# A change to a kernel

A Trainium2 kernel in Tile. Each change is traced through the code before it is run; then its result is given, and at the end why.

## The kernel

This version passes the check below. Parts that the changes do not touch are left out, as marked.

~~~python
from contextlib import ExitStack
import concourse.bass as bass
import concourse.tile as tile
from concourse import mybir
from concourse.masks import make_identity
from concourse._compat import with_exitstack
FP = mybir.dt.float32
I32 = mybir.dt.int32
AF = mybir.ActivationFunctionType
ALU = mybir.AluOpType
AX = mybir.AxisListType
ET = mybir.EngineType
DRAM = bass.MemoryType.DRAM
PSUM = bass.MemoryType.PSUM
P = 128
T = 512
NT = T // P
C = 384
CT = C // P
WIDTHS = (
    376, 352, 336, 320, 320, 312, 304, 296, 296, 296, 288, 280, 280, 280, 272, 272,
    272, 264, 264, 264, 256, 256, 248, 248, 248, 240, 240, 240, 232, 232, 224, 224,
)
EPS = 1e-5
# ... lines 25 to 42 left out
):
    nc = tc.nc
    B, S, H = x.shape
    N = B * S
    DI = init_h.shape[0]
    E, _, I = rgate_w.shape
    KH = H // P
    NJ = DI // P
    NI = I // P
    NTILE = N // P
    NCHUNK = N // T
    CPS = S // T
    assert len(WIDTHS) == E and max(WIDTHS) <= C and list(WIDTHS) == sorted(WIDTHS, reverse=True)
    KOV = -(-(N - WIDTHS[-1]) // C)
    least = [sum(w + 1 for w in WIDTHS[E - m :]) for m in range(1, E + 1)]
    MAXOV = max(m + 1 + (N - n) // C for m, n in enumerate(least) if n <= N)
    NCOL = (E + MAXOV) * CT
    xf = x.rearrange("b s h -> (b s) h")
    of = out.rearrange("b s h -> (b s) h")
    const = ctx.enter_context(tc.tile_pool(name="const", bufs=1))
    dram = ctx.enter_context(tc.tile_pool(name="dram", bufs=1, space=DRAM))
    rec1 = dram.tile([N + 1, H], FP, name="rec1")
    rec2 = dram.tile([N + 1, 3 * H], FP, name="rec2")
    def work(name):
        return pools["work"].tile([P, 512], FP, tag="w", name=name)
    pools = {}
    ident = const.tile([P, P], FP, name="ident")
    make_identity(nc, ident)
    ones = const.tile([P, P], FP, name="ones")
    nc.vector.memset(ones, 1.0)
    upper = const.tile([P, P], FP, name="upper")
# ... lines 74 to 77 left out
    def iota(name, n, step, base, cm=0):
        ti = const.tile([P, n], I32, name=name + "_i", tag="iota_i")
        nc.gpsimd.iota(ti, pattern=[[step, n]], base=base, channel_multiplier=cm)
        tf = const.tile([P, n], FP, name=name)
        nc.vector.tensor_copy(tf, ti)
        return tf
    NIO = max(NCOL, P)
# ... lines 85 to 87 left out
    wid = const.tile([P, E], FP, name="wid")
# ... lines 89 to 91 left out
    mhalf = const.tile([P, NT], FP, name="mhalf")
    nc.vector.memset(mhalf, -0.5)
    gw = const.tile([P, KH, E], FP, name="gw")
    nc.sync.dma_start(out=gw, in_=gate_w.rearrange("(k p) e -> p k e", p=P))
    b2b = const.tile([P, H], FP, name="b2b")
    nc.sync.dma_start(out=b2b, in_=b2.unsqueeze(0).to_broadcast([P, H]))
    carry = const.tile([P, NJ], FP, name="carry")
    rank = const.tile([P, NTILE], FP, name="rank")
    emax = const.tile([P, NTILE], FP, name="emax")
    idx = const.tile([P, NCOL], I32, name="idx")
    ovexp = const.tile([P, MAXOV], I32, name="ovexp")
    nov = const.tile([P, 1], I32, name="nov")
    eid = const.tile([P, E], I32, name="eid")
    def expert(where):
        e = nc.values_load(
            where, engines=[ET.SP], min_val=0, max_val=E - 1,
            skip_runtime_bounds_check_because="the numbers of experts, or a count of them, clamped",
        )
        return [w[bass.ds(e, 1)].rearrange("o a b -> (o a) b") for w in (rgate_w, rup_w, rdown_w)]
    class Chunk:
        def __init__(self, alloc, alloc_w, name, cols, width, w_src):
            self.alloc, self.alloc_w, self.name, self.w_src = alloc, alloc_w, name, w_src
            self.width = width
            self.tiles = [
                (t, min(P, width - t * P), cols[t]) for t in range(-(-width // P))
            ]
        def weights(self):
            self.wt = []
            for tag, src, k in zip("gud", self.w_src(), (KH, KH, NI)):
                w = self.alloc_w([P, KH * I], f"{self.name}_w{tag}")
                w = w.rearrange("p (k f) -> p k f", k=k)
                nc.sync.dma_start(out=w, in_=src.rearrange("(k p) f -> p k f", p=P))
                self.wt.append(w)
        def _gather(self, rec, width, tag):
            rows = []
            for t, n, col in self.tiles:
                r = self.alloc([P, width], tag, f"{self.name}_{tag}_{t}")
                nc.gpsimd.indirect_dma_start(
                    out=r[:n, :], out_offset=None, in_=rec[:, :],
                    in_offset=bass.IndirectOffsetOnAxis(ap=col[:n, :], axis=0),
                )
                rows.append(r)
            return rows
        def gather_in(self):
            self.xs = self._gather(rec1, H, "xs")
        def gather_rest(self):
            self.rest = self._gather(rec2, 3 * H, "rest")
        def transpose(self, t):
            if t >= len(self.tiles):
                return
            n = self.tiles[t][1]
            if t == 0:
                self.xsT = self.alloc([P, KH, C], "xsT", f"{self.name}_xsT")
            ps = work(f"{self.name}_tp{t}")
            for k in range(KH):
                nc.tensor.transpose(
                    ps[:, k * P : k * P + n], self.xs[t][:n, k * P : (k + 1) * P], ident[:n, :n]
                )
            nc.vector.tensor_copy(
                self.xsT[:, :, t * P : t * P + n],
                ps.rearrange("p (k q) -> p k q", k=KH)[:, :, :n],
            )
        def compute(self, between):
            wg, wu, wd = self.wt
            xsT, alloc, name, W = self.xsT, self.alloc, self.name, self.width
            accs = [pools["acc"].tile([P, H], FP, tag="acc", name=f"{name}_acc{m}") for m in range(KH)]
            def down(j, h):
                for m in range(KH):
                    nc.tensor.matmul(
                        accs[m][:, :W], lhsT=wd[:, j, m * P : (m + 1) * P], rhs=h[:, :W],
                        start=(j == 0), stop=(j == NI - 1),
                    )
            last = None
            for j in range(NI):
                g = work(f"{name}_g{j}")
                u = work(f"{name}_u{j}")
                for o, w in ((g, wg), (u, wu)):
                    for k in range(KH):
                        nc.tensor.matmul(
                            o[:, :W], lhsT=w[:, k, j * P : (j + 1) * P], rhs=xsT[:, k, :W],
                            start=(k == 0), stop=(k == KH - 1),
# ... lines 173 to 177 left out
                nc.vector.tensor_tensor(h[:, :W], sig[:, :W], u[:, :W], ALU.mult)
                if last is not None:
                    down(*last)
                last = (j, h)
# ... lines 182 to 185 left out
            for m in range(KH):
                nc.scalar.copy(self.yT[:, m, :W], accs[m][:, :W])
        def finish(self, t):
            if t >= len(self.tiles):
                return
            _, n, col = self.tiles[t]
            name, alloc, r = self.name, self.alloc, self.rest[t]
            ps = work(f"{name}_tb{t}")
            for m in range(KH):
                nc.tensor.transpose(
                    ps[:n, m * P : (m + 1) * P], self.yT[:, m, t * P : t * P + n], ident
                )
            z = alloc([P, H], "z", f"{name}_z{t}")
            nc.vector.tensor_tensor(z[:n, :], ps[:n, :], r[:n, 2 * H :], ALU.add)
            s = alloc([P, H], "s", f"{name}_s{t}")
            nc.scalar.activation(s[:n, :], z[:n, :], AF.Sigmoid)
            nc.vector.tensor_tensor(z[:n, :], z[:n, :], s[:n, :], ALU.mult)
            nc.vector.tensor_tensor(z[:n, :], z[:n, :], r[:n, H : 2 * H], ALU.mult)
            nc.vector.tensor_tensor(z[:n, :], z[:n, :], r[:n, :H], ALU.add)
            nc.gpsimd.indirect_dma_start(
                out=of[:, :], out_offset=bass.IndirectOffsetOnAxis(ap=col[:n, :], axis=0),
                in_=z[:n, :], in_offset=None, bounds_check=N - 1, oob_is_err=False,
            )
    NW = 7
    turn = iter(range(3 * E))
    def alloc_w(shape, name):
        i = next(turn) % NW
        return pools["wa" if i < 4 else "wb"].tile(shape, FP, tag=f"w{i}", name=name)
    def alloc2(shape, tag, name):
        bufs = {"xs": 2 * CT, "xsT": 2, "sig": 2, "h": 3, "z": 3, "s": 2, "yT": 2, "rest": CT + 1}
        pool = pools["in" if tag in ("xs", "xsT") else "by"]
        return pool.tile(shape, FP, tag=tag, name=name, bufs=bufs[tag])
    chunks = [
        Chunk(
            alloc2, alloc_w, f"e{e}", [idx[:, e * CT + t : e * CT + t + 1] for t in range(CT)],
            WIDTHS[e], lambda e=e: expert(eid[0:1, e : e + 1]),
        )
        for e in range(E)
    ]
    KINDS = "fihgu"
    NP = DI // (2 * P)
    JC = NP * len(KINDS)
    SC = 7 * JC
    NJOB = NCHUNK * JC
    HT = T // 2
    KQ = KH // 2
    cols = {
        "f": (W1, DI), "i": (W1, 2 * DI), "h": (W1, 0), "g": (sgate_w, 0), "u": (sup_w, 0),
    }
    sdram = [dram.tile([P, 4 * KQ * P], FP, name=f"sdram{q}") for q in range(JC)]
    c1 = ExitStack()
    wd = c1.enter_context(tc.tile_pool(name="wd", bufs=1))
    hp = c1.enter_context(tc.tile_pool(name="hp", bufs=11))
    xp = c1.enter_context(tc.tile_pool(name="xp", bufs=6))
    op = c1.enter_context(tc.tile_pool(name="op", bufs=2))
    sm = c1.enter_context(tc.tile_pool(name="sm", bufs=2))
    one = c1.enter_context(tc.tile_pool(name="one", bufs=1))
    ps_u = c1.enter_context(tc.tile_pool(name="ps_u", bufs=1, space=PSUM))
    pools["work"] = c1.enter_context(tc.tile_pool(name="ps_p", bufs=1, space=PSUM))
    cj = ExitStack()
    jp = cj.enter_context(tc.tile_pool(name="jp", bufs=2, side="right"))
    ps_b = cj.enter_context(tc.tile_pool(name="ps_b", bufs=3, space=PSUM, side="right"))
    ps_c = cj.enter_context(tc.tile_pool(name="ps_c", bufs=2, space=PSUM, side="right"))
    ps_a = cj.enter_context(tc.tile_pool(name="ps_a", bufs=1, space=PSUM, side="right"))
    now = 0
    steps = {}
    def at(slot, what, *args):
        assert slot >= now
        steps.setdefault(slot, []).append(lambda: what(*args))
    xnTs = {}
    class Prep:
        def __init__(self, c):
            self.c = c
            self.xs = {}
        def load(self, t):
            i = self.c * NT + t
            x_t = xp.tile([P, H], FP, tag="x", name=f"x{i}")
            nc.sync.dma_start(out=x_t, in_=xf[i * P : (i + 1) * P, :])
            self.xs[t] = x_t
        def stats(self, t):
            i = self.c * NT + t
            if t == 0:
                self.mv = sm.tile([P, NT, 2], FP, tag="mv", name=f"mv{self.c}")
            st = sm.tile([P, 6], FP, tag="st", name=f"st{i}")
            nc.vector.bn_stats(st, self.xs[t])
            nc.vector.bn_aggr(self.mv[:, t, :], st)
            nc.sync.dma_start(out=rec2[i * P : (i + 1) * P, :H], in_=self.xs[t])
            if t == NT - 1:
                self.rs = sm.tile([P, NT], FP, tag="rs", name=f"rs{self.c}")
                nc.vector.tensor_scalar(self.rs, self.mv[:, :, 1], EPS, None, ALU.add)
                nc.gpsimd.tensor_tensor(self.rs, self.rs, mhalf, ALU.pow)
        def normal(self, t):
            nc.vector.tensor_scalar(
                self.xs[t], self.xs[t], self.mv[:, t, 0:1], self.rs[:, t : t + 1],
                ALU.subtract, ALU.mult,
            )
        def transpose(self, t):
            if t == 0:
                xnTs[self.c] = jp.tile([P, KH, T], FP, tag="xnT", name=f"xnT{self.c}")
            tp = work(f"tp{self.c * NT + t}")
            for k in range(KH):
                nc.tensor.transpose(
                    tp[:, k * P : (k + 1) * P], self.xs[t][:, k * P : (k + 1) * P], ident
                )
            nc.scalar.copy(
                xnTs[self.c][:, :, t * P : (t + 1) * P],
                tp.rearrange("p (k q) -> p k q", k=KH),
            )
        def router(self):
            lgp = work(f"lgp{self.c}")
            for k in range(KH):
                nc.tensor.matmul(
                    lgp[:E, :], lhsT=gw[:, k, :], rhs=xnTs[self.c][:, k, :],
                    start=(k == 0), stop=(k == KH - 1),
                )
            self.lgT = xp.tile([E, T], FP, tag="x", name=f"lgT{self.c}")
            nc.scalar.copy(self.lgT, lgp[:E, :])
        def logits(self):
            self.ps = work(f"lgt{self.c}")
            for t in range(NT):
                nc.tensor.transpose(
                    self.ps[:, t * E : (t + 1) * E], self.lgT[:, t * P : (t + 1) * P],
                    ident[:E, :E],
                )
        def choose(self):
            c = self.c
            lg = self.ps[:, : NT * E].rearrange("p (t e) -> p t e", t=NT)
            self.top = top = sm.tile([P, NT], FP, tag="top", name=f"top{c}")
            nc.vector.tensor_reduce(top, lg, AX.X, ALU.max)
            oh = sm.tile([P, NT, E], FP, tag="oh", name=f"oh{c}")
            nc.vector.tensor_tensor(
                oh, lg, top.unsqueeze(2).to_broadcast([P, NT, E]), ALU.is_equal
            )
            nc.vector.tensor_tensor(
                oh, oh, desc.unsqueeze(1).to_broadcast([P, NT, E]), ALU.mult
            )
            nc.vector.tensor_reduce(emax[:, c * NT : (c + 1) * NT], oh, AX.X, ALU.max)
        def score(self):
            self.sc = sm.tile([P, NT], FP, tag="sc", name=f"sc{self.c}")
            nc.scalar.activation(self.sc, self.top, AF.Sigmoid)
        def scale(self, t):
            i = self.c * NT + t
            xn = self.xs.pop(t)
            nc.vector.tensor_scalar(xn, xn, self.sc[:, t : t + 1], None, ALU.mult)
            at(now + 2, lambda: nc.sync.dma_start(out=rec1[i * P : (i + 1) * P, :], in_=xn))
        def plan(self, g):
            for t in range(NT):
                at(g + 2 + 2 * t, self.load, t)
                at(g + (12, 14, 17, 19)[t], self.stats, t)
                at(g + (47, 49, 52, 54)[t], self.normal, t)
                at(g + (51, 53, 56, 58)[t], self.transpose, t)
                at(g + (116, 118, 121, 123)[t], self.scale, t)
            at(g + 66, self.router)
            at(g + 78, self.logits)
            at(g + 81, self.choose)
            at(g + 108, self.score)
    first = Prep(0)
    for t in range(NT):
        first.load(t)
    vrow = const.tile([4 * NJ, P], FP, name="vrow")
    nc.sync.dma_start(out=vrow[0 : 3 * NJ, :], in_=b1.rearrange("(c p) -> c p", p=P))
    nc.sync.dma_start(out=vrow[3 * NJ :, :], in_=init_h.rearrange("(c p) -> c p", p=P))
    natural = {}
    def load(n):
        q = n % JC
        src, base = cols[KINDS[q % 5]]
        base += q // 5 * 2 * P
        w = natural[n] = jp.tile([P, KH, 2 * P], FP, tag="nat", name=f"nat{n}", bufs=4)
        nc.sync.dma_start(
            out=w, in_=src[:, base : base + 2 * P].rearrange("(k p) f -> p k f", p=P)
        )
    for n in range(3):
        load(n)
    zrow = op.tile([1, H], FP, tag="o", name="zrow")
    nc.vector.memset(zrow, 0.0)
    nc.gpsimd.dma_start(out=rec1[N : N + 1, :], in_=zrow)
    for q in range(3):
        nc.gpsimd.dma_start(out=rec2[N : N + 1, q * H : (q + 1) * H], in_=zrow)
    w2, sd = (wd.tile([P, NJ, H], FP, name=nm) for nm in ("w2", "sd"))
    def load_out(w, src):
        nc.sync.dma_start(out=w, in_=src.rearrange("(k p) f -> p k f", p=P))
    def blocks(n):
        w = natural[n]
        return [w[:, k : k + KQ, m : m + P] for m in (0, P) for k in (0, KQ)]
    sums = {}
    def sum_tile(n):
        sums[n] = jp.tile([P, 4, KQ, P], FP, tag="sums", name=f"sums{n}", bufs=3)
    def combine(n, q):
        if q == 0:
            sum_tile(n)
        s = sums[n]
        A11, A12, A21, A22 = blocks(n)
        if q == 0:
            nc.gpsimd.tensor_tensor(s[:, 0], A21, A22, ALU.add)
        elif q == 1:
            nc.vector.tensor_tensor(s[:, 1], s[:, 0], A11, ALU.subtract)
        elif q == 3:
            nc.vector.tensor_tensor(s[:, 3], A12, s[:, 1], ALU.subtract)
        else:
            nc.gpsimd.tensor_tensor(s[:, 2], A11, A21, ALU.subtract)
    def save(n):
        nc.sync.dma_start(
            out=sdram[n % JC][:, :], in_=sums[n].rearrange("p s k f -> p (s k f)")
        )
    def fetch(n):
        sum_tile(n)
        nc.sync.dma_start(
            out=sums[n].rearrange("p s k f -> p (s k f)"), in_=sdram[n % JC][:, :]
        )
    for n in range(NJOB):
        if n >= 3:
            at(7 * (n - 2) + 2, load, n)
        if n >= 2 * JC:
            at(7 * (n - 2) + 4, fetch, n)
        elif n:
            for q, s in ((0, 1), (1, 3), (3, 4), (2, 5)):
                at(7 * (n - 1) + s, combine, n, q)
        if n // JC == 1:
            at(7 * n, save, n)
    for slot, w, src in ((30, w2, W2), (60, sd, sdown_w)):
        at(slot, load_out, w, src)
    tsum = {}
    def t_sum(c, q):
        b = xnTs[c]
        B11, B12, B21, B22 = (
            b[:, k : k + KQ, m : m + HT] for k in (0, KQ) for m in (0, HT)
        )
        o = jp.tile([P, KQ, HT], FP, tag=f"t{q}", name=f"t{q}_{c}", bufs=1)
        l, r = {
            1: lambda: (B12, B11), 2: lambda: (B22, tsum[c, 1]),
            3: lambda: (B22, B12), 4: lambda: (B21, tsum[c, 2]),
        }[q]()
        nc.vector.tensor_tensor(o, l, r, ALU.subtract)
        tsum[c, q] = o
    for c in range(1, NCHUNK):
        for q, s in ((1, -5), (2, -2), (3, 3), (4, 8)):
            at(SC * c + s, t_sum, c, q)
    outs, banks = {}, {}
    def multiply(name, n):
        c, q = divmod(n, JC)
        p, kind = q // 5, KINDS[q % 5]
        A11, A12, A21, A22 = blocks(n)
        S = sums.get(n)
        b = xnTs[c]
        def B(k, m):
            return b[:, k * KQ : (k + 1) * KQ, m * HT : (m + 1) * HT]
        lhs, rhs, bank = {
            "P1": lambda: (A11, B(0, 0), "b"),
            "P2": lambda: (A12, B(1, 0), "a"),
            "P3": lambda: (S[:, 3], B(1, 1), "c"),
            "P4": lambda: (A22, tsum[c, 4], "b"),
            "P5": lambda: (S[:, 0], tsum[c, 1], "c"),
            "P6": lambda: (S[:, 1], tsum[c, 2], "b"),
            "P7": lambda: (S[:, 2], tsum[c, 3], "b"),
        }[name]()
        new = name in ("P1", "P2", "P5")
        if new:
            pool = {"a": ps_a, "b": ps_b, "c": ps_c}[bank]
            banks[n, bank] = pool.tile([P, 512], FP, tag=bank, name=f"{bank}{n}")
        ps = banks[n, bank][:, :HT]
        for k in range(KQ):
            nc.tensor.matmul(
                ps, lhsT=lhs[:, k, :], rhs=rhs[:, k, :],
                start=(new and k == 0), stop=(k == KQ - 1),
                skip_group_check=True,
            )
        def part(tag, bufs):
            o = jp.tile([P, HT], FP, tag=tag, name=f"{tag}{n}", bufs=bufs)
            outs[n, tag] = o
            return o
        def evict(o, block):
            if block is None or kind in "gu":
                nc.scalar.copy(o, ps)
            else:
                g = "hfi".index(kind)
                col = g * NJ + 2 * p + block
                nc.scalar.activation(o, ps, AF.Identity, bias=vec[:, col : col + 1])
        if name == "P1":
            outs[n] = jp.tile([P, 2, T], FP, tag="out", name=f"{kind}{c}_{p}", bufs=7)
            evict(part("p1", 2), 0)
            return
        o = outs[n]
        if name == "P2":
            nc.vector.tensor_tensor(o[:, 0, :HT], ps, outs.pop((n, "p1")), ALU.add)
        elif name == "P5":
            evict(part("p5", 3), None)
        elif name == "P6":
            evict(part("u2", 2), 0)
        elif name == "P3":
            nc.vector.tensor_tensor(o[:, 0, HT:], ps, outs.pop((n, "u2")), ALU.add)
        elif name == "P7":
            u3 = part("u3", 1)
            evict(u3, 1)
            nc.gpsimd.tensor_tensor(o[:, 1, HT:], outs.pop((n, "u3")), outs.pop((n, "p5")), ALU.add)
        elif name == "P4":
            evict(o[:, 1, :HT], 1)
            natural.pop(n)
    ORDER = (("P1", 0), ("P4", 2), ("P5", 0), ("P7", 1), ("P2", 0), ("P6", 0), ("P3", 0))
    rnn_h, ffn_h = {}, {}
    class Cell:
        def __init__(self, c, p, s):
            self.c, self.p, self.s = c, p, s
        def tmp(self, tag, bufs=2):
            return jp.tile([P, T], FP, tag=tag, name=f"{tag}{self.c}_{2 * self.p + self.s}", bufs=bufs)
        def low(self):
            n = JC * self.c + 5 * self.p
            self.f, self.i, self.h = (outs[n + q][:, self.s, :] for q in range(3))
            self.m = self.tmp("m")
            nc.vector.scalar_tensor_tensor(self.m, self.f, 0.0, self.i, ALU.min, ALU.min)
        def less(self):
            for v in (self.f, self.i):
                nc.gpsimd.tensor_tensor(v, self.m, v, ALU.subtract)
        def exp(self, v):
            v = getattr(self, v)
            nc.scalar.activation(v, v, AF.Exp)
        def weigh(self):
            for v in (self.i, self.f):
                nc.gpsimd.tensor_tensor(v, self.m, v, ALU.add)
        def negative(self):
            self.e = self.tmp("e")
            nc.scalar.activation(self.e, self.h, AF.Relu, scale=-1.0)
        def half(self):
            nc.scalar.activation(self.e, self.e, AF.Exp, scale=-1.0, bias=ln_half[:, 0:1])
        def value(self):
            nc.vector.scalar_tensor_tensor(self.h, self.h, 0.0, self.e, ALU.max, ALU.add)
        def total(self):
            self.d = self.tmp("d", 1)
            nc.vector.tensor_tensor(self.d, self.i, self.f, ALU.add)
        def spread(self):
            d, a, b = self.d, self.i, self.f
            nc.vector.scalar_tensor_tensor(d, self.e, 0.5, d, ALU.add, ALU.mult)
            nc.vector.scalar_tensor_tensor(a, self.e, 0.5, a, ALU.add, ALU.mult)
            nc.vector.tensor_tensor(b, b, self.h, ALU.mult)
        def invert(self):
            nc.vector.reciprocal(self.d, self.d)
        def divide(self, v):
            v = getattr(self, v)
            nc.vector.tensor_tensor(v, v, self.d, ALU.mult)
        def scan(self):
            c, p, s = self.c, self.p, self.s
            j = 2 * p + s
            if s == 0:
                rnn_h[c, p] = hp.tile([P, 2, T], FP, tag="h", name=f"h{c}_{p}")
            h = rnn_h[c, p][:, s, :]
            start = ginit if c % CPS == 0 else carry
            nc.vector.tensor_tensor_scan(
                h, self.i, self.f, start[:, j : j + 1], ALU.mult, ALU.add
            )
            if (c + 1) % CPS:
                nc.vector.tensor_copy(carry[:, j : j + 1], h[:, T - 1 : T])
        def plan(self, g):
            for slot, what in zip(
                ((15, 16, 18, 19, 20, 21, 22, 23, 24, 25, 26, 27, 30, 31, 32),
                 (24, 25, 28, 29, 30, 31, 31, 32, 34, 35, 36, 37, 40, 41, 42))[self.s],
                (self.low, self.less, (self.exp, "m"), (self.exp, "f"), (self.exp, "i"),
                 self.weigh, self.negative, self.half, self.value, self.total, self.spread,
                 self.invert, (self.divide, "i"), (self.divide, "f"), self.scan),
            ):
                at(g + slot, *(what if isinstance(what, tuple) else (what,)))
    class Hidden:
        def __init__(self, c, p):
            self.c, self.p = c, p
            self.n = JC * c + 5 * p + 3
        def sigmoid(self, s):
            if s == 0:
                self.sig = jp.tile([P, 2, T], FP, tag="sig", name=f"ssig{self.c}_{self.p}", bufs=1)
            nc.scalar.activation(self.sig[:, s, :], outs[self.n][:, s, :], AF.Sigmoid)
        def silu(self):
            nc.vector.tensor_tensor(self.sig, self.sig, outs[self.n], ALU.mult)
        def up(self):
            h = hp.tile([P, 2, T], FP, tag="h", name=f"sh{self.c}_{self.p}")
            nc.vector.tensor_tensor(h, self.sig, outs[self.n + 1], ALU.mult)
            ffn_h[self.c, self.p] = h
        def plan(self, g):
            at(g + 37, self.sigmoid, 0)
            at(g + 38, self.sigmoid, 1)
            at(g + 43, self.silu)
            at(g + 45, self.up)
    for c in range(NCHUNK):
        if c + 1 < NCHUNK:
            Prep(c + 1).plan(SC * c)
        for p in range(NP):
            g = SC * c + 7 * 5 * p
            Cell(c, p, 0).plan(g)
            Cell(c, p, 1).plan(g)
            Hidden(c, p).plan(g)
    def put_out(i, half, o, bias):
        if bias is not None:
            nc.gpsimd.tensor_tensor(o, o, bias, ALU.add)
        at(now + 2, lambda: nc.sync.dma_start(
            out=rec2[i * P : (i + 1) * P, (half + 1) * H : (half + 2) * H], in_=o
        ))
    def project_out():
        for c in range(NCHUNK):
            for half, (w, hs, bias) in enumerate(((w2, rnn_h, b2b), (sd, ffn_h, None))):
                for t in range(NT):
                    i = c * NT + t
                    acc = ps_u.tile([P, H], FP, tag="u", name=f"acc{half}_{i}")
                    for j in range(NJ):
                        nc.tensor.matmul(
                            acc, lhsT=hs[c, j // 2][:, j % 2, t * P : (t + 1) * P],
                            rhs=w[:, j, :], start=(j == 0), stop=(j == NJ - 1),
                        )
                        if j == NJ - 1:
                            o = op.tile([P, H], FP, tag="o", name=f"o{half}_{i}")
                            nc.scalar.copy(o, acc)
                            at(now + 1, put_out, i, half, o, bias)
                        yield
    class Dispatch:
        G = 16
        def big(self, shape, name):
            return xp.tile(shape, FP, tag="x", name=name)
        def bc(self, ap, n):
            return ap.unsqueeze(2).to_broadcast([P, ap.shape[1], n])
        def rep(self, ap, n):
            return ap.unsqueeze(1).to_broadcast([P, n, ap.shape[1]])
        run = None
        oos = []
        def ranks(self, q):
            G = self.G
# ... lines 606 to 610 left out
            prev = self.big([P, G, E], f"prev{q}")
            if self.run is None:
                nc.vector.memset(prev[:, 0, :], 0.0)
            else:
                nc.vector.tensor_copy(prev[:, 0, :], self.run)
            for i in range(1, G):
# ... lines 617 to 619 left out
            self.run = sm.tile([P, E], FP, name=f"run{q}", tag="run")
            nc.vector.tensor_tensor(self.run, prev[:, G - 1, :], oh[:, G - 1, :], ALU.add)
            ps = work(f"bef{q}")
            nc.tensor.matmul(
                ps, lhsT=upper, rhs=oh.rearrange("p t e -> p (t e)"), start=True, stop=False
            )
            nc.tensor.matmul(
                ps, lhsT=ones, rhs=prev.rearrange("p t e -> p (t e)"), start=False, stop=True
            )
            nc.vector.tensor_tensor(
                prev, ps.rearrange("p (t e) -> p t e", t=G), oh, ALU.mult
            )
            nc.vector.tensor_reduce(rank[:, q : q + G], prev, AX.X, ALU.add)
        def places(self):
            one, bc, rep, big = self.one, self.bc, self.rep, self.big
            ps = work("cps")
            nc.tensor.matmul(ps[:, :E], lhsT=ones, rhs=self.run, start=True, stop=True)
            self.cnt = cnt = one.tile([P, E], FP, name="cnt")
            nc.vector.tensor_copy(cnt, ps[:, :E])
            key = one.tile([P, E], FP, name="key")
            nc.vector.scalar_tensor_tensor(key, cnt, float(E), desc, ALU.mult, ALU.add)
            self.pos = pos = one.tile([P, E], FP, name="pos")
            self.we = one.tile([P, E], FP, name="we")
            ee = one.tile([P, E], FP, name="ee")
            HE = E // 2
# ... lines 645 to 659 left out
        def further(self):
            one, bc, rep, big = self.one, self.bc, self.rep, self.big
            rest = one.tile([P, E], FP, name="left")
            nc.vector.tensor_tensor(rest, self.cnt, self.we, ALU.subtract)
            extra = one.tile([P, E], FP, name="extra")
            HE = E // 2
# ... lines 666 to 669 left out
            incl = one.tile([P, E], FP, name="incl")
            nc.vector.tensor_tensor_scan(incl, ones[:, :E], extra, 0.0, ALU.mult, ALU.add)
            nc.vector.tensor_copy(nov, incl[:, E - 1 : E])
            oe = one.tile([P, MAXOV], FP, name="oe")
            HO = MAXOV // 2
# ... lines 675 to 680 left out
            self.far = far = one.tile([P, E], FP, name="far")
# ... lines 682 to 684 left out
            self.near = near = one.tile([P, E], FP, name="near")
            nc.vector.scalar_tensor_tensor(near, self.pos, 512.0, self.we, ALU.mult, ALU.add)
        def slots(self):
            bc, rep, big, one, G = self.bc, self.rep, self.big, self.one, self.G
            near = one.tile([P, NTILE], FP, name="nears")
            far = one.tile([P, NTILE], FP, name="fars")
# ... lines 691 to 697 left out
            def integer(name, src, op, by):
                i = one.tile([P, NTILE], I32, name=name + "_i", tag="int", bufs=2)
                nc.vector.tensor_scalar(i, src, by, None, op)
                f = one.tile([P, NTILE], FP, name=name)
                nc.vector.tensor_copy(f, i)
                return f
            both = one.tile([P, NTILE], I32, name="both")
# ... lines 705 to 713 left out
            slot = one.tile([P, NTILE], I32, name="slot")
            nc.vector.tensor_copy(slot, far)
            self.col = integer("col", slot, ALU.logical_shift_right, 7)
            self.lo = integer("lo", slot, ALU.bitwise_and, P - 1)
        def row(self, i):
            oo = self.big([P, P + NCOL], f"oo{i}")
            nc.vector.tensor_scalar(
                oo[:, :P], iot[:, :P], self.lo[:, i : i + 1], None, ALU.is_equal
            )
            nc.vector.tensor_scalar(
                oo[:, P:], iot[:, :NCOL], self.col[:, i : i + 1], tokm[:, i : i + 1],
                ALU.is_equal, ALU.mult,
            )
            self.oos.append(oo)
        def enter(self, i):
            if i == 0:
                self.tab = work("tab")
            oo = self.oos.pop(0)
            nc.tensor.matmul(
                self.tab[:, :NCOL], lhsT=oo[:, :P], rhs=oo[:, P:],
                start=(i == 0), stop=(i == NTILE - 1),
            )
            if i == NTILE - 1:
                nc.vector.tensor_scalar(idx, self.tab[:, :NCOL], float(N), None, ALU.add)
    for t in range(NT):
        first.stats(t)
    for t in range(NT):
        first.normal(t)
        first.transpose(t)
    vps = work("vps")
    nc.tensor.transpose(vps[:, : 4 * NJ], vrow, ident[: 4 * NJ, : 4 * NJ])
    vec = const.tile([P, 4 * NJ], FP, name="vec")
    nc.vector.tensor_copy(vec, vps[:, : 4 * NJ])
    bias_h, bias_f, bias_i = (vec[:, g * NJ : (g + 1) * NJ] for g in range(3))
    h0 = vec[:, 3 * NJ :]
    ginit = const.tile([P, NJ], FP, name="ginit")
    ge = const.tile([P, NJ], FP, name="ge")
    nc.vector.tensor_scalar(ge, h0, 0.0, None, ALU.min)
    nc.scalar.activation(ge, ge, AF.Exp)
    nc.vector.tensor_scalar(ginit, ge, 1.0, None, ALU.add)
    nc.vector.reciprocal(ginit, ginit)
    nc.vector.tensor_tensor(ge, ge, ginit, ALU.mult)
    nc.vector.scalar_tensor_tensor(ginit, h0, 0.0, ge, ALU.max, ALU.add)
    ln_half = const.tile([P, 1], FP, name="ln_half")
    nc.vector.memset(ln_half, -0.6931471805599453)
    for q in (0, 1, 3, 2):
        combine(0, q)
    for q in range(1, 5):
        t_sum(0, q)
    at(2, first.router)
    at(6, first.logits)
    at(9, first.choose)
    at(38, first.score)
    for t in range(NT):
        at(43 + t, first.scale, t)
    d = Dispatch()
    d.one = one
    GC = d.G // NT
    for q in range(NCHUNK // GC - 1):
        at(SC * GC * (q + 1) - 13, d.ranks, q)
    last = SC * (NCHUNK - 1)
    for slot, what in (
        (12, lambda: d.ranks(NCHUNK // GC - 1)), (18, d.places), (47, d.further), (53, d.slots),
    ):
        at(last + slot, what)
    early = 24
    for i in range(early):
        slot = last + (82 + i // 2 if i < 12 else 114 + (i - 12) // 2)
        at(slot, d.row, i)
        at(slot + 3, d.enter, i)
    fill = project_out()
    LAG = SC + 12
    END = SC * NCHUNK + 12
    filled = 0
    for now in range(END):
        name, back = ORDER[now % 7]
        n = now // 7 - back
        if 0 <= n < NJOB:
            multiply(name, n)
        for step in steps.pop(now, ()):
            step()
        while filled < (now + 1 - LAG) * 2 * NT * NJ // SC:
            next(fill)
            filled += 1
    cj.close()
    c2 = ExitStack()
    pools["wa"] = c2.enter_context(
        tc.tile_pool(name="wa", bufs=1, side="right", reuse_waits="tile")
    )
    pools["in"] = c2.enter_context(
        tc.tile_pool(name="in2", bufs=2, side="right", reuse_waits="tile")
    )
    ps_w = ctx.enter_context(
        tc.tile_pool(name="ps_w", bufs=4, space=PSUM, side="right", reuse_waits="tile")
    )
    chunks[0].weights()
    rows, entered = early, early
    for k, _ in enumerate(fill):
        now += 1
        for step in steps.pop(now, ()):
            step()
        while rows < NTILE and rows < entered + 4:
            d.row(rows)
            rows += 1
        if k >= 2 and entered < NTILE:
            d.enter(entered)
            entered += 1
            if entered == NTILE:
                pools["work"] = ps_w
                chunks[0].gather_in()
        t = k - (2 * NT * NJ - 1 - CT)
        if 0 <= t < CT:
            chunks[0].transpose(t)
    while steps:
        now += 1
        for step in steps.pop(now, ()):
            step()
    c1.close()
    pools["acc"] = ctx.enter_context(
        tc.tile_pool(name="ps_acc", bufs=4, space=PSUM, reuse_waits="tile")
    )
    with ExitStack() as c3:
        pools["wb"] = c3.enter_context(tc.tile_pool(name="wb", bufs=1, reuse_waits="tile"))
        pools["by"] = c3.enter_context(tc.tile_pool(name="by", bufs=2, reuse_waits="tile"))
        chunks[1].weights()
        chunks[1].gather_in()
        for e, chunk in enumerate(chunks):
            chunk.gather_rest()
            between = {j: [] for j in range(NI)}
            for t in range(CT):
                if e:
                    between[1 + t].append(lambda t=t: chunks[e - 1].finish(t))
                if e + 1 < E:
                    between[4 + t].append(lambda t=t: chunks[e + 1].transpose(t))
            if e + 2 < E:
                between[6] += [chunks[e + 2].weights, chunks[e + 2].gather_in]
            chunk.compute(between)
        for t in range(CT):
            chunks[-1].finish(t)
    c2.close()
    with tc.tile_pool(name="wo", bufs=3) as wo, tc.tile_pool(name="so", bufs=3) as so:
# ... lines 855 to 858 left out
        with tc.For_i(0, n, 1) as i:
            ci = so.tile([P, CT], I32, tag="ci", name="ci")
            nc.vector.tensor_copy(ci, idx[:, bass.ds(i * CT + E * CT, CT)])
            def alloc(shape, tag, name):
                return so.tile(shape, FP, tag=tag, name=name)
            chunk = Chunk(
                alloc, lambda shape, name: wo.tile(shape, FP, tag="w", name=name), "ov", [ci[:, t : t + 1] for t in range(CT)], C,
                lambda: expert(ovexp[0:1, bass.ds(i, 1)]),
            )
            chunk.weights()
# ... lines 869 to 875 left out
_INS = [
# ... lines 877 to 880 left out
_OUTS = [((8, 1024, 512), "float32")]
def kernel(**inputs):
# ... lines 883 to 889 left out
    for name in _INS:
        a = _np.ascontiguousarray(inputs[name])
        arrays[f"in_{name}_dram"] = a
        args.append(nc.dram_tensor(f"in_{name}_dram", a.shape, _mybir.dt.from_np(a.dtype), kind="ExternalInput").ap())
    for i, (shape, dtype) in enumerate(_OUTS):
        dt = _mybir.dt.from_np(_np.dtype(dtype))
        args.append(nc.dram_tensor(f"out_{i}_dram", shape, dt, kind="ExternalOutput").ap())
# ... lines 897 to 902 left out
~~~

## The check

Each version is built for the chip and then run in the instruction-level simulator with its race detector on. The run must end, and the outputs must be finite and agree with the reference within bounds. A version can fail by a data race, a semaphore race, a deadlock, NaN or inf, wrong values, a read of memory that it has not written, or a refusal by the build. The simulator fills memory that was never written with NaN and refuses most reads of bytes that still belong to an earlier tile. Tile gives a tile its slot at its first write; tiles of one tag take their slots in the order in which the code first writes them, while other ready work may be reordered; a deadlock over slots is found when the kernel is built.

## Change 1, to the kernel above

~~~diff
--- before.py
+++ after.py
@@ -190,6 +190,7 @@
                 return
             _, n, col = self.tiles[t]
             name, alloc, r = self.name, self.alloc, self.rest[t]
+            nc.vector.tensor_tensor(r[:n, H : 2 * H], r[:n, H : 2 * H], b2b[:n, :], ALU.add)
             ps = work(f"{name}_tb{t}")
             for m in range(KH):
                 nc.tensor.transpose(
@@ -234,10 +235,9 @@
     }
     sdram = [dram.tile([P, 4 * KQ * P], FP, name=f"sdram{q}") for q in range(JC)]
     c1 = ExitStack()
-    wd = c1.enter_context(tc.tile_pool(name="wd", bufs=1))
-    hp = c1.enter_context(tc.tile_pool(name="hp", bufs=11))
-    xp = c1.enter_context(tc.tile_pool(name="xp", bufs=6))
-    op = c1.enter_context(tc.tile_pool(name="op", bufs=2))
+    hp = c1.enter_context(tc.tile_pool(name="hp", bufs=10))
+    xp = c1.enter_context(tc.tile_pool(name="xp", bufs=5))
+    op = c1.enter_context(tc.tile_pool(name="op", bufs=1))
     sm = c1.enter_context(tc.tile_pool(name="sm", bufs=2))
     one = c1.enter_context(tc.tile_pool(name="one", bufs=1))
     ps_u = c1.enter_context(tc.tile_pool(name="ps_u", bufs=1, space=PSUM))
@@ -245,8 +245,7 @@
     cj = ExitStack()
     jp = cj.enter_context(tc.tile_pool(name="jp", bufs=2, side="right"))
     ps_b = cj.enter_context(tc.tile_pool(name="ps_b", bufs=3, space=PSUM, side="right"))
-    ps_c = cj.enter_context(tc.tile_pool(name="ps_c", bufs=2, space=PSUM, side="right"))
-    ps_a = cj.enter_context(tc.tile_pool(name="ps_a", bufs=1, space=PSUM, side="right"))
+    ps_x = cj.enter_context(tc.tile_pool(name="ps_x", bufs=1, space=PSUM, side="right"))
     now = 0
     steps = {}
     def at(slot, what, *args):
@@ -356,14 +355,11 @@
         )
     for n in range(3):
         load(n)
-    zrow = op.tile([1, H], FP, tag="o", name="zrow")
+    zrow = op.tile([1, H], FP, tag="o", name="zrow", bufs=4)
     nc.vector.memset(zrow, 0.0)
     nc.gpsimd.dma_start(out=rec1[N : N + 1, :], in_=zrow)
     for q in range(3):
         nc.gpsimd.dma_start(out=rec2[N : N + 1, q * H : (q + 1) * H], in_=zrow)
-    w2, sd = (wd.tile([P, NJ, H], FP, name=nm) for nm in ("w2", "sd"))
-    def load_out(w, src):
-        nc.sync.dma_start(out=w, in_=src.rearrange("(k p) f -> p k f", p=P))
     def blocks(n):
         w = natural[n]
         return [w[:, k : k + KQ, m : m + P] for m in (0, P) for k in (0, KQ)]
@@ -402,8 +398,6 @@
                 at(7 * (n - 1) + s, combine, n, q)
         if n // JC == 1:
             at(7 * n, save, n)
-    for slot, w, src in ((30, w2, W2), (60, sd, sdown_w)):
-        at(slot, load_out, w, src)
     tsum = {}
     def t_sum(c, q):
         b = xnTs[c]
@@ -440,8 +434,11 @@
         }[name]()
         new = name in ("P1", "P2", "P5")
         if new:
-            pool = {"a": ps_a, "b": ps_b, "c": ps_c}[bank]
-            banks[n, bank] = pool.tile([P, 512], FP, tag=bank, name=f"{bank}{n}")
+            if bank == "b":
+                ps = ps_b.tile([P, 512], FP, tag="b", name=f"b{n}")
+            else:
+                ps = ps_x.tile([P, 512], FP, tag=f"x{(n + (bank == 'a')) % 2}", name=f"{bank}{n}")
+            banks[n, bank] = ps
         ps = banks[n, bank][:, :HT]
         for k in range(KQ):
             nc.tensor.matmul(
@@ -569,28 +566,127 @@
             Cell(c, p, 0).plan(g)
             Cell(c, p, 1).plan(g)
             Hidden(c, p).plan(g)
-    def put_out(i, half, o, bias):
-        if bias is not None:
-            nc.gpsimd.tensor_tensor(o, o, bias, ALU.add)
-        at(now + 2, lambda: nc.sync.dma_start(
+    HC = H // 2
+    UNIT = ("P1", "P2", "P6", "P5", "P7", "P3", "P4")
+    tdram = {}
+    def out_block(half, k, m):
+        w = (W2, sdown_w)[half].rearrange("(q k p) f -> p q k f", k=2, p=P)
+        return w[:, :, k, m * HC : (m + 1) * HC]
+    def out_tile(name):
+        return op.tile([P, NP, HC], FP, tag="wo", name=name, bufs=3)
+    def out_load(half):
+        blks = []
+        for k in range(2):
+            for m in range(2):
+                w = hp.tile([P, NP, HC], FP, tag="h", name=f"wo{half}_{k}{m}")
+                nc.sync.dma_start(out=w, in_=out_block(half, k, m))
+                blks.append(w)
+        out_blks[half] = blks
+    out_blks = {}
+    def out_sum(half, q):
+        B11, B12, B21, B22 = out_blks[half][:4]
+        l, r = {
+            1: lambda: (B12, B11), 3: lambda: (B22, B12),
+            2: lambda: (B22, out_blks[half][4]), 4: lambda: (B21, out_blks[half][5]),
+        }[q]()
+        o = out_tile(f"ot{half}_{q}")
+        nc.gpsimd.tensor_tensor(o, l, r, ALU.subtract)
+        if q in (1, 2):
+            out_blks[half].append(o)
+        d = tdram[half, q] = dram.tile([P, NP * HC], FP, name=f"tdram{half}_{q}")
+        at(now + 3, lambda: nc.sync.dma_start(out=d[:, :], in_=o.rearrange("p q f -> p (q f)")))
+    for half in range(2):
+        at(16 + 40 * half, out_load, half)
+        for k, q in enumerate((1, 2, 4, 3)):
+            at(28 + 40 * half + 4 * k, out_sum, half, q)
+    units = [(c, half, q) for c in range(NCHUNK) for half in range(2) for q in range(2)]
+    out_w, out_s = {}, {}
+    out_next = iter([(u, name) for u in units for name in UNIT])
+    def out_fetch():
+        u, name = next(out_next, (None, None))
+        if u is None:
+            return
+        half = u[1]
+        o = out_w[u, name] = out_tile(f"w{name}_{half}")
+        if name in ("P1", "P2", "P3"):
+            k, m = {"P1": (0, 0), "P2": (1, 0), "P3": (1, 1)}[name]
+            nc.sync.dma_start(out=o, in_=out_block(half, k, m))
+        else:
+            q = {"P5": 1, "P6": 2, "P7": 3, "P4": 4}[name]
+            nc.sync.dma_start(out=o.rearrange("p q f -> p (q f)"), in_=tdram[half, q][:, :])
+    HALF = 2 * P
+    def out_part(c, half, p):
+        h = (rnn_h, ffn_h)[half][c, p]
+        return [h[:, k, m * HALF : (m + 1) * HALF] for m in range(2) for k in range(2)]
+    def out_combine(c, half, q, p):
+        if p == 0:
+            out_s[q] = op.tile([P, NP, HALF], FP, tag=f"s{q}", name=f"s{q}_{c}_{half}")
+        A11, A12, A21, A22 = out_part(c, half, p)
+        o = out_s[q][:, p, :]
+        eng, l, r, op_ = {
+            1: lambda: (nc.gpsimd, A21, A22, ALU.add),
+            2: lambda: (nc.vector, out_s[1][:, p, :], A11, ALU.subtract),
+            3: lambda: (nc.gpsimd, A11, A21, ALU.subtract),
+            4: lambda: (nc.vector, A12, out_s[2][:, p, :], ALU.subtract),
+        }[q]()
+        eng.tensor_tensor(o, l, r, op_)
+    for c in range(NCHUNK):
+        g = SC * (c + 1)
+        fast = c == NCHUNK - 1
+        for k, q in enumerate((1, 2, 3, 4)):
+            for p in range(NP):
+                j = 4 * k + p
+                at(g + 9 + (j // 2 if fast else j), out_combine, c, 0, q, p)
+                at(g + (33 + j // 2 if fast else 56 + j), out_combine, c, 1, q, p)
+    def store_out(o, i, half):
+        nc.sync.dma_start(
             out=rec2[i * P : (i + 1) * P, (half + 1) * H : (half + 2) * H], in_=o
-        ))
+        )
     def project_out():
-        for c in range(NCHUNK):
-            for half, (w, hs, bias) in enumerate(((w2, rnn_h, b2b), (sd, ffn_h, None))):
-                for t in range(NT):
-                    i = c * NT + t
-                    acc = ps_u.tile([P, H], FP, tag="u", name=f"acc{half}_{i}")
-                    for j in range(NJ):
-                        nc.tensor.matmul(
-                            acc, lhsT=hs[c, j // 2][:, j % 2, t * P : (t + 1) * P],
-                            rhs=w[:, j, :], start=(j == 0), stop=(j == NJ - 1),
-                        )
-                        if j == NJ - 1:
-                            o = op.tile([P, H], FP, tag="o", name=f"o{half}_{i}")
-                            nc.scalar.copy(o, acc)
-                            at(now + 1, put_out, i, half, o, bias)
-                        yield
+        for n, u in enumerate(units):
+            c, half, q = u
+            chain, side = (
+                ps_u.tile([P, 512], FP, tag=f"u{(n + k) % 2}", name=f"u{k}_{n}") for k in range(2)
+            )
+            i = [c * NT + q, c * NT + q + 2]
+            o = [op.tile([P, H], FP, tag="o", name=f"o{half}_{j}", bufs=4) for j in i]
+            part = {}
+            def evict(name, ps, bufs=1):
+                t = part[name] = op.tile([P, HC], FP, tag="e" + name, name=f"{name}_{n}", bufs=bufs)
+                nc.scalar.copy(t, ps)
+            for name in UNIT:
+                w = out_w.pop((u, name))
+                ps = (side if name in ("P2", "P5", "P3") else chain)[:, :HC]
+                for p in range(NP):
+                    if name in ("P1", "P2", "P4"):
+                        lhs = out_part(c, half, p)[{"P1": 0, "P2": 1, "P4": 3}[name]]
+                    else:
+                        lhs = out_s[{"P5": 1, "P6": 2, "P7": 3, "P3": 4}[name]][:, p, :]
+                    nc.tensor.matmul(
+                        ps, lhsT=lhs[:, q * P : (q + 1) * P], rhs=w[:, p, :],
+                        start=(p == 0 and name in ("P1", "P2", "P5")), stop=(p == NP - 1),
+                        skip_group_check=True,
+                    )
+                    if p == NP - 1:
+                        if name == "P1":
+                            evict("p1", ps)
+                        elif name == "P2":
+                            nc.vector.tensor_tensor(o[0][:, :HC], ps, part["p1"], ALU.add)
+                        elif name == "P6":
+                            evict("u2", ps)
+                        elif name == "P5":
+                            evict("p5", ps)
+                        elif name == "P7":
+                            evict("u3", ps)
+                            nc.gpsimd.tensor_tensor(o[1][:, HC:], part["u3"], part["p5"], ALU.add)
+                        elif name == "P3":
+                            nc.vector.tensor_tensor(o[0][:, HC:], ps, part["u2"], ALU.add)
+                            at(now + 2, store_out, o[0], i[0], half)
+                        else:
+                            nc.scalar.copy(o[1][:, :HC], ps)
+                            at(now + 2, store_out, o[1], i[1], half)
+                        out_fetch()
+                    yield
     class Dispatch:
         G = 16
         def big(self, shape, name):
@@ -782,9 +878,17 @@
         at(slot, d.row, i)
         at(slot + 3, d.enter, i)
     fill = project_out()
-    LAG = SC + 12
+    PER = len(UNIT) * NP * 2
     END = SC * NCHUNK + 12
     filled = 0
+    def due(slot):
+        c, s = divmod(slot, SC)
+        if c == 0:
+            return 0
+        part = min(max(s - 11, 0) / 54, 1) + min(max(s - 66, 0) / 70, 1)
+        return int((2 * (c - 1) + part) * PER)
+    for k in range(3):
+        at(SC - 12 + 2 * k, out_fetch)
     for now in range(END):
         name, back = ORDER[now % 7]
         n = now // 7 - back
@@ -792,7 +896,7 @@
             multiply(name, n)
         for step in steps.pop(now, ()):
             step()
-        while filled < (now + 1 - LAG) * 2 * NT * NJ // SC:
+        while filled < due(now):
             next(fill)
             filled += 1
     cj.close()
@@ -808,22 +912,27 @@
     )
     chunks[0].weights()
     rows, entered = early, early
-    for k, _ in enumerate(fill):
-        now += 1
+    TAIL = 48
+    for k in range(TAIL):
+        now = END + k
         for step in steps.pop(now, ()):
             step()
-        while rows < NTILE and rows < entered + 4:
-            d.row(rows)
-            rows += 1
-        if k >= 2 and entered < NTILE:
+        for _ in range(2 * PER * k // TAIL, 2 * PER * (k + 1) // TAIL):
+            next(fill)
+        for _ in range(1 if k < 4 else 2):
+            if rows < NTILE and rows < entered + 4:
+                d.row(rows)
+                rows += 1
+        if k >= 2 and entered < rows:
             d.enter(entered)
             entered += 1
             if entered == NTILE:
                 pools["work"] = ps_w
                 chunks[0].gather_in()
-        t = k - (2 * NT * NJ - 1 - CT)
-        if 0 <= t < CT:
+        t = k - (TAIL - CT)
+        if t >= 0:
             chunks[0].transpose(t)
+    assert entered == NTILE
     while steps:
         now += 1
         for step in steps.pop(now, ()):
~~~

### Trace

1. Hunks in order.
 - `finish`: adds `b2b` to `r[:n, H:2H]` on VectorE.
 - Pools: `wd` is gone, `hp` goes 11→10, `xp` 6→5, `op` 2→1.
 - PSUM: `ps_c` and `ps_a` become `ps_x`, tags `x0`/`x1`.
 - `zrow`: `bufs=4` on tag `o`. `w2`, `sd` and `load_out` are removed.
 - `multiply`: `P5` and `P2` take their banks from `ps_x`.
 - Output projection: Strassen-like. `out_load` uses tag `h`, `out_sum` uses tag `wo` and DRAM `tdram`, `out_combine` uses tags `s1`..`s4`, `project_out` uses banks `u0`/`u1`, tags `e*` and `o`.
 - Pacing: `due`, three early `out_fetch`, and a tail of `TAIL = 48` with new row pacing.

2. Sizes. H=512 and N=8192, so NTILE=64 and NCHUNK=16. DI is not printed; the slots up to 123 and `due`'s 66+70=136 fit DI=1024, giving NJ=8, NP=4, JC=20, SC=140. For MAXOV, m=29 gives n=8134 and 30+0=30, so NCOL=186, and an `oo` tile of 314 floats stays under 2 KiB.

3. SBUF per partition. Removed: `wd` 2×16 KiB, one `h` of 4 KiB, one `x` of 2 KiB, making 38 KiB. `op` was 2×2=4 KiB. It is now `o` 8, `wo` 12, `s1`..`s4` 16, `e*` 4, making 40 KiB. The net is −2 KiB, so space closes.

4. PSUM. The main loop needs `u0`,`u1` (2), `w` (1), `b` (3), `x0`,`x1` (2), which is 8 banks. The tail needs 2+1+4=7. Later 4+4=8. It fits.

5. Do two live tiles meet in `x0`/`x1`? Take n=4: `P5(4)` takes x0 and `P2(4)` takes x1. For n=5: `P5(5)` takes x1 after `P2(4)` is read, and `P2(5)` takes x0 after `P3(4)`, the last use of the c tile of job 4. `ORDER` places P3 at position 6, before the next job's P2. No cycle. `start` only clears a bank whose previous tile is finished.

6. New algebra. `out_sum` gives T1=B12−B11, T2=B22−T1, T4=B21−T2, T3=B22−B12; the appends put T1 at index 4 and T2 at 5, as the lambdas read them. `out_combine` gives S1=A21+A22, S2=S1−A11, S3=A11−A21, S4=A12−S2. The chain bank accumulates P1, P6, P7, P4. The side bank holds P2, then P5 with a new start, then P3. C11=P2+p1, C12=(P5+P3)+u2, C22=u3+p5, C21=chain. Rows `c*NT+q` and `+2` match the 256-token halves. Values close. `b2b` is now added to the gathered columns H:2H, which are half 0's output, so the bias also closes.

7. Is `out_s[q]` rebound too early? Half 1 rebinds s1 at offset 56. `due` reaches 44 steps at offset 54, and P5 of the second half-0 unit ends at step 43. s3 is rebound at 64; P7 ends at step 47, reached at 58. s4 is rebound at 68, after all half-0 work at 65. In the tail, s1 is rebound at offset 33 (k=21) with 49 steps filled, above 43. First uses come later than the combines: P6 of half 0 needs step 8 at offset 20, and s2 is complete at 16. This closes.

8. Tag `h` with 10 slots. With eight tiles of chunk c live, the next r0 (32) and f0 (45) make 10. The next, at 67, follows the release of the rnn tiles at 65. The one at 137 follows `due(136)`, which finishes half 1. In chunk 0, four weight blocks at 16 and four at 56 stay within 8 live. It fits with no spare.

9. Tag `wo`, 3 slots: three fetches run ahead, then each finished product frees one before `out_fetch` requests the next. It closes. `tdram` is stored by slot 83 and fetched from slot 128 on.

10. Tail rows: `entered` becomes 64 at k=41, the transposes run at 45..47, and at most four `oo` tiles wait, under the five slots. The `assert` holds.

11. Tag `x`, cut from 6 to 5. In a middle chunk: four `x` loads at g+2..8 live until about g+125, with `lgT` at g+66..78. That is exactly 5. `ranks` at g+127 comes after them; its other tiles are partly left out.

12. Tag `x` at the start needs separate counting. `first.load(t)` writes x0..x3 before the loop, which is 4 slots. They stay in `first.xs` until `scale`, planned by `at(43 + t, first.scale, t)`, which reads and rewrites each tile; a further DMA to `rec1` reads it two slots later.

13. Who comes next in the tag? `Prep(1).plan(0)` registers `at(g + 2 + 2 * t, self.load, t)`, so x4 is at slot 2. `at(2, first.router)` is registered much further down, after `Dispatch`. `steps.setdefault(slot, []).append` keeps that order, so slot 2 runs `Prep(1).load(0)` and then `first.router`. The first writes of the tag are therefore x0, x1, x2, x3, x4, lgT0. Before the change these six filled six slots exactly.

14. With five slots, x4 takes the fifth, its DMA needing only input data. `nc.scalar.copy(self.lgT, lgp[:E, :])` then needs a sixth. Can any holder be freed first?
 - x0..x3: released only after `scale`, which reads `self.sc`. `score` computes that from `self.top`, `choose` reduces `top` from `self.ps`, and `logits` makes `ps` by transposing `self.lgT`, which is lgT0 itself.
 - x4: its release waits for chunk 1's `scale`, which needs chunk 1's lgT, a later tile of the same tag.
 
 Every holder waits on lgT0, and lgT0 waits on a holder.

15. Could reordering escape this? Other ready work may move, but the first writes of one tag keep code order, so lgT0 cannot overtake x4. No `bufs=` on either `xp.tile(..., tag="x")` overrides the 5. More time frees nothing, since the cycle consists of data dependences and slots.

16. Weighing. Steps 3 to 10 find no fault in space, banks, algebra or the new rings. The cut of `xp` to 5 closes a slot cycle around the first `lgT`, on every schedule and before any output exists. The build should find it while allocating slots, as a deadlock rather than a lack of space. The remaining doubt is only whether the order at slot 2 is as read.

Verdict before the run: it deadlocks (chance of passing: 4 in 100).

### Result

The version deadlocked.

~~~text
DeadlockException: Deadlock detected!
Tile lgT0_302 (needed by I-303, InstTensorCopy from kernel.py::301) is waiting for a slot of tag 'x' of pool 'xp' (bufs=5); all of that tag's slots are held by x0_183, x1_185, x2_187, x3_189, x4_295.
Tile nat24_1529 (needed by I-1530, InstDMACopy from kernel.py::353) is waiting for a slot of tag 'nat' of pool 'jp' (bufs=4); all of that tag's slots are held by nat20_1282, nat21_1339, nat22_1398, nat23_1457.
Tile sums23_1514 (needed by I-1515, InstTensorTensor from kernel.py::375) is waiting for a slot of tag 'sums' of pool 'jp' (bufs=3); all of that tag's slots are held by sums20_1331, sums21_1388, sums22_1445.
Tile wP5_0_2847 (needed by I-2848, InstDMACopy from kernel.py::616) is waiting for a slot of tag 'wo' of pool 'op' (bufs=3); all of that tag's slots are held by wP1_0_2596, wP2_0_2646, wP6_0_2691.
If the tiles on a line above must be live at the same time, raise bufs= for their tag or give some of them another tag.
  line 1006, in kernel: with _tile.TileContext(nc) as tc:
~~~

## Trying a fix

Step 14 of the trace found this fault: `lgT0_302` waits for a slot of tag `x` in `xp` (bufs=5), all held by `x0_183` to `x4_295`. The line `bufs=5` set it off; a repair has to supply the sixth slot.

~~~diff
--- before.py
+++ after.py
@@ -237,5 +237,5 @@
     c1 = ExitStack()
     hp = c1.enter_context(tc.tile_pool(name="hp", bufs=10))
-    xp = c1.enter_context(tc.tile_pool(name="xp", bufs=5))
+    xp = c1.enter_context(tc.tile_pool(name="xp", bufs=6))
     op = c1.enter_context(tc.tile_pool(name="op", bufs=1))
     sm = c1.enter_context(tc.tile_pool(name="sm", bufs=2))
~~~

With six slots `lgT0` is written beside x0 to x4, and `score` can release the holders; the waits on `nat`, `sums` and `wo` should then clear as consequences. The slot costs 2 KiB per partition, exactly the margin step 3 left, so the pools' total equals the passing kernel's. The remaining risk is a hidden fault in the new output path, mainly `hp` at ten slots without spare; its releases appear to precede each reuse. Chance of passing: 85 in 100.

The patched version passed the check.

The pass confirms that a sixth slot of tag `x` removes the deadlock, and that no second fault fails the check; the patched version was not run on a chip. The patch cures the fault for the check and adds no order. It gives up the cut of `xp`, with its 2 KiB per partition, and keeps the rest. The try's "a repair has to supply the sixth slot" is too strict: with chunk 1's first load placed after `first.router`, `lgT0` would take the fifth slot, and the printed lines show no cycle from that.

## Why change 1 failed

The rule that decides the case is Tile's, as the check states it: first writes of one tag keep code order, so a tile cannot overtake an earlier one of its tag, and a slot is free only after its holder's last use. Before the change the sixth slot held lgT0, so its copy could run while x0 to x4 were live, whatever the order at slot 2.

On a chip. The build stops while the instructions are being ordered, so no program exists and nothing reaches a chip.

The trace in hindsight. Steps 13 and 14 decided it: the registration order at slot 2, then the release of each holder. The message settles step 16's doubt about that order. Recounted and holding: 42 KiB removed against 40 added, PER 56, 44 steps at offset 54, 48 at offset 58, 49 at tail k=21, `entered` 64 at k=41.

One gap: step 10 covers only the tail. The early rows put six `oo` tiles (slots 82 to 84 after `last`) ahead of the first `enter` at 85, with five slots. `enter(0)` needs no later row, so no cycle follows from that; in the patched version six slots hold all six. Step 9 is off in one number: slot 128 is the first `out_fetch`, but the first fetch that reads `tdram`, for `P6`, is at slot 132; the store by slot 83 precedes both. Step 2 inferred DI=1024, and step 11 left part of `ranks` open.

To carry over. When a change lowers `bufs` of a shared tag, list that tag's first writes in the order in which the code makes them (by slot, then by registration) through the prologue as well as a middle chunk, and for each holder find whether its last use depends on the tile that waits or on a later tile of the tag.
